# A change to a kernel

A Trainium2 kernel in raw Bass. Each change is traced through the code before it is run; then its result is given, and at the end why.

## The inputs

From the reference program:

~~~python
kernel_name = 'mk_adj_preln_d1_adj_256_1eaeac'
_drawn_inputs = setup_inputs
def setup_inputs(seed: int = 0):
    np.random.seed(seed)
    _w = jnp.asarray
    def _rec_inputs():
        import jax
        import jax.numpy as jnp
        _gk = jax.random.key(seed)
        x = -0.0005207 + 1.001 * jax.random.normal(jax.random.fold_in(_gk, 1), (8, 2048, 256), jnp.float32)
        _w = (1.0 + jnp.arange(2048, dtype=jnp.float32)) ** -0.5
        _w = _w / _w.mean()
        _pij = jnp.clip(0.00390625 * _w[:, None] * _w[None, :], 0.0, 1.0)
        _a = jax.random.uniform(jax.random.fold_in(_gk, 2), (8, 2048, 2048)) < _pij
        adj = _a.astype(jnp.int32)
        return x, adj
    x, adj = _rec_inputs()
    def _L0_gnn_setup():
        import jax, jax.numpy as jnp
        import numpy as np
        B, N, D = (8, 1024, 256)
        H, HO = (4, 64)
        T = 5
        NEG = -1000000000.0
        EPS = 1e-06
        key = jax.random.key(seed)
        ks = jax.random.split(key, 6)
        nodes_embed = jax.random.normal(ks[0], (B, N, D), dtype=jnp.float32)
        node_adj = jax.random.randint(ks[1], (B, N, N), 0, T + 1)
        W = jax.random.normal(ks[2], (H, D, HO), dtype=jnp.float32) * (1.0 / np.sqrt(D))
        a_src = jax.random.normal(ks[3], (H, T, HO), dtype=jnp.float32) * 0.1
        a_dst = jax.random.normal(ks[4], (H, T, HO), dtype=jnp.float32) * 0.1
        bias = jnp.zeros((H, HO), dtype=jnp.float32)
        ln_gamma = jnp.ones((H, HO), dtype=jnp.float32)
        ln_beta = jnp.zeros((H, HO), dtype=jnp.float32)
        return {'nodes_embed': nodes_embed, 'node_adj': node_adj, 'W': W, 'a_src': a_src, 'a_dst': a_dst, 'bias': bias, 'ln_gamma': ln_gamma, 'ln_beta': ln_beta}
    _L0_gnn_all = _L0_gnn_setup()
    _L0_gnn_in = {k: v for k, v in _L0_gnn_all.items() if k in ('W', 'a_src', 'a_dst', 'bias', 'ln_gamma', 'ln_beta', )}
    del _L0_gnn_all
    return {
        "x": x,
        "adj": adj,
        "L0_gnn_W": _L0_gnn_in["W"],
        "L0_gnn_a_src": _L0_gnn_in["a_src"],
        "L0_gnn_a_dst": _L0_gnn_in["a_dst"],
        "L0_gnn_bias": _L0_gnn_in["bias"],
        "L0_gnn_ln_gamma": _L0_gnn_in["ln_gamma"],
        "L0_gnn_ln_beta": _L0_gnn_in["ln_beta"],
    }
def setup_inputs(seed=0):
    import zlib
    import numpy as np
    out = dict(_drawn_inputs(seed))
    spreads = {'L0_gnn_bias': (0.0, 0.1), 'L0_gnn_ln_gamma': (1.0, 0.2), 'L0_gnn_ln_beta': (0.0, 0.1)}
    factors = {}
    for name, (base, spread) in spreads.items():
        noise = np.random.default_rng([zlib.crc32(name.encode()), seed]).standard_normal(out[name].shape)
        drawn = base * np.exp(spread * noise) if base else spread * noise
        out[name] = jnp.asarray(drawn.astype(out[name].dtype))
    for name, factor in factors.items():
        out[name] = (out[name] * factor).astype(out[name].dtype)
    return out
~~~

## The kernel

This version passes the check below. Parts that the changes do not touch are left out, as marked.

~~~python
from contextlib import ExitStack
import concourse.bass as bass
from concourse import mybir
P = 128
HEADS, HEAD_DIM, TYPES = 4, 64, 5
DIM = HEADS * HEAD_DIM
KC = DIM // P
AUG = HEAD_DIM + 1
PROJ = 2 * HEADS * TYPES
SRC, DST = 0, HEADS * TYPES
UNIT_TILES = 4
UNIT = UNIT_TILES * P
# ... lines 13 to 17 left out
def done(n):
    return n + START + 1
def freed(n, depth):
    return n + START + 1 - depth
def wait_apart(engine, semaphore, value, passed):
    engine.wait_ge(semaphore, value)
    engine.sem_inc(passed, 1)
def in_pairs(rows):
    return rows.rearrange("(g p e) c -> p g e c", p=P, e=2)
def tile_pairs(sbuf):
    return sbuf.rearrange("p (g e) c -> p g e c", e=2)
# ... lines 29 to 37 left out
def build(nc, x, adj, W, a_src, a_dst, bias, gamma, beta, out):
    batches, nodes, _ = x.shape
    tiles = nodes // P
    all_tiles = batches * tiles
    units = all_tiles // UNIT_TILES
    groups = tiles // 4
    x_rows = x.rearrange("b n d -> (b n) d")
    adj_rows = adj.rearrange("b n m -> (b n) m")
    out_rows = out.rearrange("b n d -> (b n) d")
    h_dram = nc.dram_tensor("h_rows", (batches * nodes, HEADS * AUG), F32).ap()
    uv_dram = nc.dram_tensor("uv_rows", (batches * HEADS * P, tiles * 4 * AUG), F16).ap()
# ... lines 49 to 54 stand in the diff
        def sb(stack, name, shape, dt):
            return stack.enter_context(nc.sbuf_tensor(name, shape, dt))
        def ps(stack, name, shape, dt):
            return stack.enter_context(nc.psum_tensor(name, shape, dt))
        def sem(stack, name):
            return stack.enter_context(nc.semaphore(name))
        eps_row = sb(keep, "eps_row", [1, P], BF16)
        ident32 = sb(keep, "ident32", [P, P], F32)
        bias_b = sb(keep, "bias_b", [P, DIM], F32)
        gamma_b = sb(keep, "gamma_b", [P, DIM], F32)
        beta_b = sb(keep, "beta_b", [P, DIM], F32)
        rho = sb(keep, "rho", [P, all_tiles, HEADS], F32)
        neg_d = sb(keep, "neg_d", [P, batches * HEADS * tiles], F32)
        eps = sb(keep, "eps", [P, 2], F32)
        extremes = sb(keep, "extremes", [P, 3, HEADS], F32)
        any_edge = sb(keep, "any_edge", [P, 2, UNIT // 2], I32)
        verdict = sb(keep, "verdict", [P, 1], I32)
# ... lines 72 to 78 stand in the diff
            stats = sb(early, "stats", [P, tiles, 6], F32)
            x_loaded = [sem(early, f"x_loaded{q}") for q in (0, 1)]
            setup_block(nc, sb, ps, sem, W, a_src, a_dst, bias, gamma, beta, wx, eps_row, ident32,
                        bias_b, gamma_b, beta_b, eps, extremes, any_edge, x_rows, xt, x_loaded,
# ... lines 83 to 92 stand in the diff
def setup_block(nc, sb, ps, sem, W, a_src, a_dst, bias, gamma, beta, wx, eps_row, ident32,
                bias_b, gamma_b, beta_b, eps, extremes, any_edge, x_rows, xt, x_loaded, stats):
    tiles = xt[0].shape[1]
    with ExitStack() as s:
# ... lines 97 to 104 left out
        with nc.Block() as block:
            @block.sync
            def _(sp):
                for h in range(HEADS):
                    sp.dma_start(wx[:, :, h * HEAD_DIM:(h + 1) * HEAD_DIM],
                                 W[h].rearrange("(k p) e -> p k e", p=P)).then_inc(loaded, 16)
                last_batch = x_rows[x_rows.shape[0] - tiles * P:, :]
                sp.dma_start(tile_pairs(xt[0][:]), in_pairs(last_batch)).then_inc(x_loaded[0], 16)
                sp.wait_ge(a_clear, 1)
                for first, a in ((SRC, a_src), (DST, a_dst)):
                    for h in range(HEADS):
                        row, col = (h % 2) * HEAD_DIM, first + h * TYPES
                        with nc.allow_non_contiguous_dma(reason="1280 numbers, once"):
                            sp.dma_start(a_t[row:row + HEAD_DIM, h // 2, col:col + TYPES],
                                         a[h].rearrange("t e -> e t")).then_inc(a_loaded, 16)
                for row, to in ((bias, bias_b), (gamma, gamma_b), (beta, beta_b)):
                    flat = row.rearrange("h e -> (h e)").rearrange("(o n) -> o n", o=1)
                    sp.dma_start(to[:, :], flat.to_broadcast([P, DIM])).then_inc(broadcast, 16)
                sp.wait_ge(broadcast, 48)
            @block.gpsimd
            def _(pool):
                nc.gpsimd.memset(a_t[:], 0.0).then_inc(a_clear, 1)
                nc.gpsimd.memset(eps[:, 0:1], LN_EPS)
                nc.gpsimd.memset(eps[:, 1:2], HEAD_EPS)
                nc.gpsimd.memset(extremes[:], 0.0)
                nc.gpsimd.memset(any_edge[:], 0)
# ... lines 131 to 154 left out
            def _(dve):
                dve.wait_ge(transposed, 1)
                nc.vector.tensor_copy(w_t[:], w_ps[:]).then_inc(w_ready, 1)
                dve.wait_ge(x_loaded[0], 16)
                for t in range(tiles):
                    nc.vector.bn_stats(stats[:, t, :], xt[0][:, t, :])
                dve.wait_ge(projected, 1)
# ... lines 162 to 174 stand in the diff
        score = [sb(s, f"score{q}", [P, tiles, PROJ], F32) for q in (0, 1)]
        scoreT = [sb(s, f"scoreT{q}", [PROJ, span], F32) for q in (0, 1)]
        mean_var = sb(s, "mean_var", [P, tiles, 2], F32)
# ... lines 178 to 180 left out
        normed = [sb(s, f"normed{i}", [P, DIM], F32) for i in range(4)]
# ... lines 182 to 189 left out
        batch_max = sb(s, "batch_max", [P, 3, HEADS], F32)
        pair_max = sb(s, "pair_max", [P, pairs, HEADS], F32)
        t_ps = [ps(s, f"t_ps{i}", [P, KC, 2 * P], F32) for i in (0, 1)]
# ... lines 193 to 199 stand in the diff
        t_copied, h_made, h_copied = sem(s, "t_copied"), sem(s, "h_made"), sem(s, "h_copied")
        e_copied, sT_made, sT_copied = sem(s, "e_copied"), sem(s, "sT_made"), sem(s, "sT_copied")
        pairs_added, sum_made, sum_copied = (sem(s, "pairs_added"), sem(s, "sum_made"),
# ... lines 203 to 208 left out
        sum_stored, passed = sem(s, "sum_stored"), sem(s, "passed")
# ... lines 210 to 231 left out
        with nc.Block() as block:
            @block.gpsimd
            def _(pool):
                for one in (stats_done, mv_done, dev_done, rstd_done, shift_done, normed_done,
# ... lines 236 to 238 left out
                    pool.sem_inc(one, START)
                for one in (*x_loaded, *rows_stored, *uv_stored, sum_stored, *at_loaded):
                    pool.sem_inc(one, 16 * START)
                nc.gpsimd.memset(hsum[:, 0, :], float(span))
                nc.gpsimd.memset(hsum[:, 1, :], 0.0)
                for q in (0, 1):
                    last = nc.gpsimd.memset(haug[q][:, :, :, HEAD_DIM:AUG], 1.0)
                last.then_inc(ones_made, 1)
# ... lines 247 to 251 left out
                def slots(b, q):
                    if not is_at(b, batches):
                        cast_unit(nc, pool, adj_rows, edge_dram, edge_cast, b, q)
                    for t in range(tiles):
                        at_lo = lagging(b, q, t, HI_LAG, tiles)
                        if at_lo:
# ... lines 258 to 263 stand in the diff
                def load(b, q):
                    rows = in_pairs(x_rows[bass.ds(at(b) * span, span), :])
                    sp.dma_start(tile_pairs(xt[q][:]), rows).then_inc(x_loaded[q], 16)
                def store_uv(b, g):
                    wait_apart(sp, lo_done, done(tiles * b + 4 * g + 3), passed)
                    cols = slice(16 * g * AUG, 16 * (g + 1) * AUG)
                    four = uv_dram[bass.ds(at(b) * (HEADS * P), HEADS * P), cols]
# ... lines 271 to 273 left out
                def store_rows(b, q):
                    rows = bass.ds(at(b) * span, span)
                    wait_apart(sp, h_copied, done(tiles * b + tiles - 1), passed)
                    sp.dma_start(in_pairs(h_dram[rows, :]),
                                 tile_pairs(haug[q][:].rearrange("p t h e -> p t (h e)"))
                                 ).then_inc(rows_stored[q], 16)
                    wait_apart(sp, e_copied, done(tiles * b + tiles - 1), passed)
                    sp.dma_start(in_pairs(score_dram[rows, :]), tile_pairs(score[q][:])
                                 ).then_inc(rows_stored[q], 16)
                    wait_apart(sp, sT_copied, done(groups * b + groups - 1), passed)
                    sp.dma_start(scoreT_dram[:, rows], scoreT[q][:]).then_inc(rows_stored[q], 16)
                def store_sum(b):
                    wait_apart(sp, sum_copied, done(b), passed)
                    sp.dma_start(hsum_dram[bass.ds(at(b), 1), :], hsum[:].rearrange("o l c -> o (l c)")
                                 ).then_inc(sum_stored, 16)
                def slots(b, q):
                    if not (is_at(b, batches - 1) or is_at(b, batches)):
                        wait_apart(sp, normed_done, done(tiles * b - 1), passed)
                        load(b + 1, 1 - q)
                    if is_at(b, batches):
                        for k in range(groups):
                            sp.wait_ge(edge_cast[k % 2], 16 * (k // 2 + 1))
                            turn_unit(sp, edge_dram, at_bytes, at_loaded, k, k)
                    if not is_at(b, 0):
                        store_uv(b - 1, 0)
                        store_rows(b - 1, 1 - q)
                        store_uv(b - 1, 1)
# ... lines 301 to 306 stand in the diff
                for g in range(groups):
                    sp.wait_ge(uv_stored[g], 16 * (START + batches))
                sp.wait_ge(sum_stored, 16 * (START + batches))
            @block.scalar
            def _(act):
                def take_deviation(b):
                    act.wait_ge(mv_done, done(b))
                    act.wait_ge(rstd_done, freed(b, 1))
                    nc.scalar.activation(deviation[:], mean_var[:, :, 1], ACT.Sqrt,
                                         bias=eps[:, 0:1]).then_inc(dev_done, 1)
                def norm(b, q, t):
# ... lines 318 to 320 left out
                    nc.scalar.activation(normed[t % 4][:], xt[q][:, t, :], ACT.Relu,
                                         scale=rstd[q][:, t:t + 1], bias=shift[q][:, t:t + 1]
                                         ).then_inc(normed_done, 1)
                def copy_h(b, q, t):
# ... lines 325 to 327 left out
                    nc.scalar.activation(
                        haug[q][:, t, :, 0:HEAD_DIM],
                        h_ps[t % 4][:, 0:DIM].rearrange("p (h e) -> p h e", h=HEADS),
# ... lines 331 to 338 left out
                def exponentials(b, q, t):
                    act.wait_ge(e_copied, done(tiles * b + t + 3))
                    act.wait_ge(whole_done, freed(tiles * b + t + 3, tiles))
                    for first, scale, to in (
                            (DST, 1.0, u_exp[:, t:t + 4, :]), (DST, 0.01, v_exp[:, t:t + 4, :]),
                            (SRC, 0.99, rho[:, bass.ds(at(b) * tiles + t, 4), :])):
# ... lines 345 to 422 left out
            def _(dve):
                def take_stats(b, q, t):
                    if t == 0:
                        dve.wait_ge(x_loaded[q], 16 * done(b // 2))
# ... lines 427 to 429 left out
                def take_mean_var(b, t):
                    wait_apart(dve, stats_done, done(groups * b + t // 4), passed)
# ... lines 432 to 435 left out
                def invert_deviation(b, q):
                    dve.wait_ge(dev_done, done(b))
                    dve.wait_ge(normed_done, freed(tiles * b, tiles + 1))
                    nc.vector.reciprocal(rstd[q][:], deviation[:]).then_inc(rstd_done, 1)
                def take_shift(b, q):
                    dve.wait_ge(rstd_done, done(b))
# ... lines 442 to 456 left out
                def add_pairs(b, q):
                    wait_apart(dve, t_copied, done(pairs * b + pairs - 1), passed)
# ... lines 459 to 466 left out
                def make_uv(b, q, t):
                    if is_at(b, 0) and t == 0:
                        dve.wait_ge(ones_made, 1)
# ... lines 470 to 488 left out
                def take_sum(b):
                    dve.wait_ge(sum_made, done(b))
                    dve.wait_ge(sum_stored, 16 * (b + START))
                    nc.vector.tensor_copy(heads_of(hsum[:, 0, :])[:, :, 0:HEAD_DIM],
                                          heads_of(sum_ps[0:1, 0:DIM])).then_inc(max_done, 1)
                def take_sum_lo(b):
                    dve.wait_ge(max_done, done(3 * b + 1))
                    nc.vector.tensor_tensor(heads_of(hsum[:, 1, :])[:, :, 0:HEAD_DIM],
                                            heads_of(sum_ps[0:1, 0:DIM]),
                                            heads_of(hsum[:, 0, :])[:, :, 0:HEAD_DIM],
                                            ALU.subtract).then_inc(sum_copied, 1)
                def take_batch_max(b, q):
                    dve.wait_ge(e_copied, done(tiles * b + tiles - 1))
                    dve.wait_ge(max_done, done(3 * b - 1))
                    wait_apart(dve, pair_max_done, done(pairs * b + pairs - 1), passed)
                    nc.vector.tensor_scalar(
                        neg_d[:, bass.ds(at(b) * (HEADS * tiles), HEADS * tiles)].rearrange(
# ... lines 506 to 556 left out
                dve.sem_inc(stats_done, groups)
                for g in range(groups):
                    take_mean_var(0, 4 * g)
# ... lines 560 to 565 stand in the diff
    rows = bass.ds(k * UNIT, UNIT)
    nc.gpsimd.dma_start(edge_dram[rows, :].bitcast(F8), adj_rows[rows, :]).then_inc(edge_cast[parity], 16)
def turn_unit(sp, edge_dram, at_bytes, at_loaded, k, slot):
    sp.dma_start_transpose(at_bytes[slot][:].bitcast(U16),
# ... lines 570 to 576 stand in the diff
    passes = heads * slots
    chunks, halves = tiles // 4, 2
    half_tiles = tiles // halves
# ... lines 580 to 585 stand in the diff
        other = [sb(s, f"other{i}", [P, tiles // 2, 2 * UNIT], U8) for i in (0, 1)]
        uv = [sb(s, f"uv{i}", [P, tiles, 2 * COLS], F16) for i in (0, 1)]
        lone = [sb(s, f"lone{i}", [1, 2, 2, AUG], F16) for i in (0, 1)]
        s_row = [sb(s, f"s_row{i}", [P, span], F32) for i in (0, 1)]
# ... lines 590 to 592 left out
        y = sb(s, "y", [P, tiles, DIM], F32)
# ... lines 594 to 597 left out
        o = sb(s, "o", [P, tiles, HEAD_DIM], F32)
        scaled = sb(s, "scaled", [P, tiles, HEAD_DIM], F32)
        stat = sb(s, "stat", [P, 4, tiles], F32)
        m_ps = [ps(s, f"m_ps{i}", [P, UNIT_TILES, 512], F32) for i in (0, 1)]
        uv_loaded = [sem(s, f"uv_loaded{i}") for i in (0, 1)]
        s_loaded = [sem(s, f"s_loaded{i}") for i in (0, 1)]
        h_loaded, x_loaded, y_stored = sem(s, "h_loaded"), sem(s, "x_in_loaded"), sem(s, "y_stored")
        passed, pe_passed = sem(s, "passed"), sem(s, "pe_passed")
# ... lines 606 to 610 left out
        v_copied = sem(s, "v_copied")
        rden_done, weighted, biased = sem(s, "rden_done"), sem(s, "weighted"), sem(s, "biased")
        h_used, summed, centred = sem(s, "h_used"), sem(s, "summed"), sem(s, "centred")
# ... lines 614 to 620 stand in the diff
            cols = row[:, h * HEAD_DIM:(h + 1) * HEAD_DIM]
            return cols.unsqueeze(1).to_broadcast([P, tiles, HEAD_DIM])
        def of_node(pairs_of_tiles, j):
            return pairs_of_tiles[:, j // 2, :].rearrange("p (i e) -> p i e", e=2)[:, :, j % 2]
        def tile_of(bytes_of_unit, j, it):
            rows = of_node(bytes_of_unit[:].bitcast(F8), j)[:, it // 2 * 2 * P:(it // 2 + 1) * 2 * P]
            return rows.rearrange("p (m o) -> p m o", o=2)[:, :, it % 2]
        def half_words(bytes_of_unit, m):
            return bytes_of_unit[:, m * half_tiles // 2:(m + 1) * half_tiles // 2, :].bitcast(I32)
        with nc.Block() as block:
            @block.gpsimd
# ... lines 632 to 648 stand in the diff
                    return in_pairs(dram[bass.ds(b * span, span), :])
                def load_scores(b, h, q):
                    row = SRC + h * TYPES
                    cols = bass.ds(b * span, span)
                    sp.dma_start(s_row[q][:], scoreT_dram[row:row + 1, cols].to_broadcast([P, span])
                                 ).then_inc(s_loaded[q], 16)
                def load_uv(b, h, q):
                    rows = uv_dram[bass.ds((HEADS * b + h) * P, P), :]
# ... lines 657 to 664 stand in the diff
                    wait_apart(sp, y_done, done(HEADS * b + HEADS - 1), passed)
                    sp.dma_start(batch_rows(out_rows, b), tile_pairs(y[:])).then_inc(y_stored, 16)
                def head_window(b, h, last):
                    n, q = HEADS * b + h, h % 2
                    if not (last and h == HEADS - 1):
                        wait_apart(sp, half_used, done(halves * slots * n - 1), passed)
                        load_uv(b + (h + 1) // HEADS, (h + 1) % HEADS, 1 - q)
                    if not (last and h >= HEADS - 2):
                        wait_apart(sp, bits_done, done(chunks * n + chunks - 1), passed)
                        load_scores(b + (h + 2) // HEADS, (h + 2) % HEADS, q)
                    if h == 0 and not is_first(b):
                        wait_apart(sp, h_used, done(n - 1), passed)
                        load_h(b)
                    if h == 1 and not is_first(b):
# ... lines 679 to 684 stand in the diff
                            wait_apart(sp, checked, done(slots * n + u), passed)
                            k = slots * (b + 1) + u
                            wait_apart(sp, edge_cast[u % 2], 16 * (k // 2 + 1), passed)
                            turn_unit(sp, edge_dram, at, at_loaded, k, u)
# ... lines 689 to 704 left out
                sp.wait_ge(y_stored, 16 * (START + batches))
            @block.scalar
            def _(act):
                def take_neg(b, h, n):
# ... lines 709 to 711 left out
                    nc.scalar.activation(neg_now[q][:], neg_d[:, bass.ds(first, tiles)], ACT.Copy
                                         ).then_inc(neg_ready, 1)
                def compare(n, q, j):
                    if j == 0:
                        act.wait_ge(s_loaded[q], 16 * done(n // 2))
# ... lines 717 to 719 left out
                    one = nc.scalar.activation(of_node(bits[q][:].bitcast(I8), j), s_row[q][:], ACT.Sign,
                                               scale=-1.0, bias=neg_now[q][:, j:j + 1])
                    if j % 4 == 3:
                        one.then_inc(bits_done, 1)
# ... lines 724 to 728 left out
                def square(n):
                    act.wait_ge(centred, done(n))
                    nc.scalar.activation(scaled[:], o[:], ACT.Square).then_inc(squared, 1)
                def head_deviation(n):
                    act.wait_ge(var_done, done(n))
                    nc.scalar.activation(stat[:, 2, :], stat[:, 1, :], ACT.Sqrt, bias=eps[:, 1:2],
                                         scale=1.0 / HEAD_DIM).then_inc(dev_done, 1)
# ... lines 736 to 772 left out
            def _(pe):
                def one_pass(p, n, q, u):
                    if u == 0:
                        wait_apart(pe, uv_loaded[q], 32 * (n // 2 + 1) + 16 * START, pe_passed)
# ... lines 777 to 797 left out
            def _(dve):
                def first_bits_by_dve():
                    dve.wait_ge(s_loaded[0], 16 * done(0))
# ... lines 801 to 826 left out
                def evacuate(p, b, u, h):
# ... lines 828 to 830 left out
                    for it in range(UNIT_TILES):
                        sums = m_ps[u % 2][:, it, :]
                        last = nc.vector.scalar_tensor_tensor(
                            out=parts[:, it, :, :].rearrange("p l e -> p (l e)"), in0=sums[:, 0:COLS],
                            scalar=rho_now[:, UNIT_TILES * u + it, h:h + 1], in1=v_part[u % 2][:, it, :],
                            op0=ALU.mult, op1=ALU.add)
                    last.then_inc(evacuated, 1)
                def fold(p, n, u):
# ... lines 839 to 841 left out
                    nc.vector.tensor_tensor(num[:, UNIT_TILES * u:UNIT_TILES * (u + 1), :], parts[:, :, 0, :],
                                            parts[:, :, 1, :], ALU.add).then_inc(folded, 1)
                def invert_sums(n):
                    dve.wait_ge(folded, done(slots * n + slots - 1))
                    nc.vector.reciprocal(rden[:], num[:, :, HEAD_DIM]).then_inc(rden_done, 1)
                def weigh(n):
                    dve.wait_ge(rden_done, done(n))
                    dve.wait_ge(scale_done, done(n - 1))
                    nc.vector.tensor_tensor(o[:], num[:, :, 0:HEAD_DIM], over(rden[:]), ALU.mult
                                            ).then_inc(weighted, 1)
                def add_bias(n, h):
                    dve.wait_ge(weighted, done(n))
                    nc.vector.tensor_tensor(o[:], o[:], row_of_head(bias_b, h), ALU.add).then_inc(biased, 1)
                def relu_add_h(n, b, h):
                    dve.wait_ge(biased, done(n))
                    if h == 0:
                        dve.wait_ge(h_loaded, 16 * done(b))
                    nc.vector.scalar_tensor_tensor(
                        out=o[:], in0=o[:], scalar=0.0, in1=h_own[:, :, h * AUG:h * AUG + HEAD_DIM],
                        op0=ALU.max, op1=ALU.add).then_inc(h_used, 1)
                def head_sum(n):
                    dve.wait_ge(h_used, done(n))
                    nc.vector.tensor_reduce(stat[:, 0, :], o[:], axis=AX.X, op=ALU.add).then_inc(summed, 1)
                def centre(n):
                    dve.wait_ge(summed, done(n))
                    nc.vector.scalar_tensor_tensor(out=o[:], in0=over(stat[:, 0, :]), scalar=1.0 / HEAD_DIM,
                                                   in1=o[:], op0=ALU.mult, op1=ALU.subtract
                                                   ).then_inc(centred, 1)
                def variance(n):
                    dve.wait_ge(squared, done(n))
                    nc.vector.tensor_reduce(stat[:, 1, :], scaled[:], axis=AX.X, op=ALU.add
                                            ).then_inc(var_done, 1)
                def invert_deviation(n):
                    dve.wait_ge(dev_done, done(n))
                    nc.vector.reciprocal(stat[:, 3, :], stat[:, 2, :]).then_inc(rstd_done, 1)
                def scale(n):
                    dve.wait_ge(rstd_done, done(n))
                    nc.vector.scalar_tensor_tensor(out=scaled[:], in0=o[:], scalar=-1.0,
                                                   in1=over(stat[:, 3, :]), op0=ALU.mult,
                                                   op1=ALU.mult).then_inc(scale_done, 1)
                def times_gamma(n, b, h):
                    dve.wait_ge(scale_done, done(n))
                    nc.vector.tensor_tensor(scaled[:], scaled[:], row_of_head(gamma_b, h), ALU.mult
                                            ).then_inc(gamma_done, 1)
                def add_to_y(n, b, h):
                    cols = y[:, :, h * HEAD_DIM:(h + 1) * HEAD_DIM]
# ... lines 888 to 899 stand in the diff
                    p, q = slots * n + u, h % 2
                    before = not (first and h == 0)
                    two_before = not (first and h <= 1)
# ... lines 903 to 908 left out
                    b2, h2 = b - (h <= 1), (h - 2) % HEADS
                    mask_half(p, n, q, u, 0)
                    if u == 1 and two_before:
                        times_gamma(n - 2, b2, h2)
# ... lines 913 to 920 stand in the diff
                    other_half(p, u, 1)
                    check_quarter(p, u, h)
                    if u == 0 and two_before:
                        invert_deviation(n - 2)
                        scale(n - 2)
                    if u == 1 and two_before:
                        add_to_y(n - 2, b2, h2)
# ... lines 928 to 953 left out
                evacuate(passes - 1, batches - 1, slots - 1, HEADS - 1)
                fold(passes - 1, n, slots - 1)
# ... lines 956 to 962 stand in the diff
                centre(n)
                variance(n)
                invert_deviation(n)
# ... lines 966 to 972 stand in the diff
        top_byte = sb(s, "top_byte", [P, 1], F32)
        most = sb(s, "most", [P, 3, HEADS], F32)
# ... lines 975 to 977 left out
        with nc.Block() as block:
            @block.vector
            def _(dve):
                nc.vector.tensor_reduce(byte[:], any_edge[:].bitcast(U8), axis=AX.XY, op=ALU.max
# ... lines 982 to 987 left out
                nc.vector.tensor_scalar(good[:, 4, :], top_byte[:].to_broadcast([P, HEADS]),
# ... lines 989 to 994 left out
            def _(pool):
                pool.wait_ge(summed, 1)
                nc.gpsimd.partition_all_reduce(most[:].rearrange("p a h -> p (a h)"),
                                               extremes[:].rearrange("p a h -> p (a h)"), P,
                                               bass.bass_isa.ReduceOp.max)
                nc.gpsimd.partition_all_reduce(top_byte[:], byte[:], P, bass.bass_isa.ReduceOp.max
                                               ).then_inc(reduced, 1)
def general_block(nc, sb, ps, sem, batches, tiles, all_tiles, x_rows, adj_rows, out_rows, h_dram,
                  score_dram, scoreT_dram, ident32, bias_b, gamma_b, beta_b, eps, verdict):
    span = tiles * P
    with ExitStack() as s:
        edge = sb(s, "g_edge", [P, span], I32)
        target = sb(s, "g_target", [P, TYPES, span], F32)
        match = sb(s, "g_match", [P, span], F32)
        weight = sb(s, "g_weight", [P, span], F32)
        probs_t = sb(s, "g_probs_t", [P, tiles, P], F32)
        h_head = sb(s, "g_h_head", [P, tiles, HEAD_DIM], F32)
        source = sb(s, "g_source", [P, PROJ], F32)
        h_own = sb(s, "g_h_own", [P, DIM], F32)
        x_own = sb(s, "g_x_own", [P, DIM], F32)
# ... lines 1015 to 1017 left out
        o = sb(s, "g_o", [P, DIM], F32)
        sq = sb(s, "g_sq", [P, DIM], F32)
# ... lines 1020 to 1024 left out
        turned, turned_copied, product_done = (sem(s, "g_turned"), sem(s, "g_turned_copied"),
                                               sem(s, "g_product_done"))
        head_done, var_done, dev_done = sem(s, "g_head_done"), sem(s, "g_var_done"), sem(s, "g_dev_done")
        y_done, y_stored, chain = sem(s, "g_y_done"), sem(s, "g_y_stored"), sem(s, "g_chain")
# ... lines 1029 to 1031 left out
        def over_head(t):
            return t.unsqueeze(2).to_broadcast([P, HEADS, HEAD_DIM])
        with nc.Block() as block:
            @block.sync
            def _(sp):
                wrong = sp.value_load(verdict[0:1, 0:1], min_val=0, max_val=1)
                with sp.If(wrong > 0):
                    for one in (head_done, product_done):
                        sp.sem_inc(one, 1)
                    sp.sem_inc(y_stored, 16)
                    with sp.Fori(0, all_tiles) as n:
                        rows = bass.ds(n * P, P)
                        b = n // tiles
                        sp.wait_ge(y_stored, 16 * n + 16)
                        for to, row in ((edge, adj_rows), (source, score_dram), (x_own, x_rows)):
                            sp.dma_start(to[:], row[rows, :]).then_inc(own_loaded, 16)
                        sp.dma_start(by_head(h_own), h_dram[rows, :].rearrange(
                            "p (h e) -> p h e", h=HEADS)[:, :, 0:HEAD_DIM]).then_inc(own_loaded, 16)
                        for h in range(HEADS):
                            sp.wait_ge(head_done, HEADS * n + h + 1)
                            first = DST + h * TYPES
                            sp.dma_start(target[:], scoreT_dram[first:first + TYPES,
                                                                bass.ds(b * span, span)]
                                         .rearrange("(o t) n -> o t n", o=1)
                                         .to_broadcast([P, TYPES, span])).then_inc(head_loaded, 16)
# ... lines 1057 to 1059 left out
                        sp.wait_ge(y_done, n + 1)
                        sp.dma_start(out_rows[rows, :], o[:]).then_inc(y_stored, 16)
                    sp.wait_ge(y_stored, 16 * all_tiles + 16)
                sp.nop()
            @block.scalar
            def _(act):
                wrong = act.value_load(verdict[0:1, 0:1], min_val=0, max_val=1)
                with act.If(wrong > 0):
                    with act.Fori(0, all_tiles) as n:
                        for h in range(HEADS):
# ... lines 1070 to 1072 left out
                            act.wait_ge(turned, HEADS * n + h + 1)
                            for quarter in range(tiles // 4):
                                cols = slice(4 * quarter, 4 * quarter + 4)
                                last = nc.scalar.activation(probs_t[:, cols, :], t_ps[:, cols, :], ACT.Copy)
                            last.then_inc(turned_copied, 1)
                        act.wait_ge(var_done, n + 1)
                        nc.scalar.activation(hstat[:, 2, :], hstat[:, 1, :], ACT.Sqrt, bias=eps[:, 1:2],
                                             scale=1.0 / HEAD_DIM).then_inc(dev_done, 1)
                act.nop()
            @block.tensor
            def _(pe):
                wrong = pe.value_load(verdict[0:1, 0:1], min_val=0, max_val=1)
                with pe.If(wrong > 0):
                    with pe.Fori(0, all_tiles) as n:
                        for h in range(HEADS):
# ... lines 1088 to 1091 left out
                            last.then_inc(turned, 1)
# ... lines 1093 to 1102 left out
            def _(dve):
# ... lines 1104 to 1106 left out
                with dve.If(wrong > 0):
                    with dve.Fori(0, all_tiles) as n:
# ... lines 1109 to 1149 left out
                        nc.vector.tensor_reduce(hstat[:, 1, :], by_head(sq), axis=AX.X, op=ALU.add
                                                ).then_inc(var_done, 1)
                        dve.wait_ge(dev_done, n + 1)
# ... lines 1153 to 1157 left out
                        nc.vector.tensor_tensor(o[:], o[:], x_own[:], ALU.add).then_inc(y_done, 1)
# ... lines 1159 to 1178 left out
~~~

## The check

Each version is built for the chip and then run in the instruction-level simulator with its race detector on. The run must end, and the outputs must be finite and agree with the reference within bounds. A version can fail by a data race, a semaphore race, a deadlock, NaN or inf, wrong values, a read of memory that it has not written, or a refusal by the build. The simulator fills memory that was never written with NaN and refuses most reads of bytes that still belong to an earlier tile.

## Change 1, to the kernel above

~~~diff
--- before.py
+++ after.py
@@ -49,6 +49,8 @@
     score_dram = nc.dram_tensor("score_rows", (batches * nodes, PROJ), F32).ap()
     scoreT_dram = nc.dram_tensor("score_cols", (PROJ, batches * nodes), F32).ap()
     edge_dram = nc.dram_tensor("edge_pairs", (batches * nodes, nodes // 2), U16).ap()
+    xb_dram = nc.dram_tensor("x_and_beta", (batches * nodes, DIM), F32).ap()
+    betas_dram = nc.dram_tensor("betas", (nodes, DIM), F32).ap()
     hsum_dram = nc.dram_tensor("h_sum", (batches, 2 * HEADS * AUG), F16).ap()
     keep = ExitStack()
     with keep:
@@ -72,7 +74,9 @@
         at = [sb(keep, f"at{u}", [P, tiles // 2, 2 * UNIT], U8) for u in range(groups)]
         at_loaded = [sem(keep, f"at_loaded{u}") for u in range(groups)]
         edge_cast = [sem(keep, f"edge_cast{i}") for i in (0, 1)]
+        beta_added = sem(keep, "beta_added")
         turned = (edge_dram, at, at_loaded, edge_cast)
+        shifted = (xb_dram, betas_dram, beta_added)
         with ExitStack() as early:
             wx = sb(early, "wx", [P, KC, DIM + PROJ], F32)
             xt = [sb(early, f"xt{q}", [P, tiles, DIM], F32) for q in (0, 1)]
@@ -83,10 +87,10 @@
                         stats)
             rows_block(nc, sb, ps, sem, batches, tiles, groups, x_rows, adj_rows, wx, ident32, rho,
                        neg_d, eps, extremes, h_dram, uv_dram, score_dram, scoreT_dram, hsum_dram,
-                       xt, stats, x_loaded, turned)
+                       xt, stats, x_loaded, turned, beta, shifted)
         edges_block(nc, sb, ps, sem, batches, tiles, units, x_rows, adj_rows, out_rows,
                     h_dram, uv_dram, scoreT_dram, hsum_dram, eps_row, bias_b, gamma_b, beta_b,
-                    rho, neg_d, eps, any_edge, turned)
+                    rho, neg_d, eps, any_edge, turned, shifted)
         verdict_block(nc, sb, ps, sem, extremes, any_edge, verdict)
         general_block(nc, sb, ps, sem, batches, tiles, all_tiles, x_rows, adj_rows, out_rows, h_dram,
                       score_dram, scoreT_dram, ident32, bias_b, gamma_b, beta_b, eps, verdict)
@@ -162,13 +166,14 @@
                 nc.vector.tensor_copy(wx[:, :, DIM:DIM + PROJ], v_ps[:, :, 0:PROJ])
 def rows_block(nc, sb, ps, sem, batches, tiles, groups, x_rows, adj_rows, wx, ident32, rho, neg_d,
                eps, extremes, h_dram, uv_dram, score_dram, scoreT_dram, hsum_dram, xt, stats, x_loaded,
-               turned):
+               turned, beta, shifted):
     pairs = tiles // 2
     steps = batches // 2
     span = tiles * P
     COPY_LAG, ACROSS_LAG, EXP_LAG, HI_LAG = 4, 7, 9, 13
     PRODUCT_LAG, SCORE_LAG, SUM_LAG, UV_LAG = 1, 2, 3, 5
     edge_dram, at_bytes, at_loaded, edge_cast = turned
+    xb_dram, betas_dram, beta_added = shifted
     WHOLES = 8
     with ExitStack() as s:
         haug = [sb(s, f"haug{q}", [P, tiles, HEADS, AUG], F32) for q in (0, 1)]
@@ -193,7 +198,7 @@
         h_ps = [ps(s, f"h_ps{i}", [P, 512], F32) for i in range(4)]
         sT_ps = ps(s, "sT_ps", [P, 4 * P], F32)
         sum_ps = ps(s, "sum_ps", [P, 512], F32)
-        ones_made = sem(s, "ones_made")
+        ones_made, first_rows = sem(s, "ones_made"), sem(s, "first_rows")
         stats_done, mv_done, dev_done = sem(s, "stats_done"), sem(s, "mv_done"), sem(s, "dev_done")
         rstd_done, shift_done = sem(s, "rstd_done"), sem(s, "shift_done")
         normed_done, transposed = sem(s, "normed_done"), sem(s, "transposed")
@@ -258,6 +263,9 @@
                             split_lo(*at_lo)
                 for b in range(batches):
                     slots(b, b % 2)
+                    if b == batches // 2:
+                        pool.wait_ge(first_rows, 32)
+                        add_betas(nc, xb_dram, betas_dram, beta_added, 0, span)
                 slots(batches, 0)
             @block.sync
             def _(sp):
@@ -301,6 +309,10 @@
                         store_sum(b - 1)
                         for g in range(2, groups):
                             store_uv(b - 1, g)
+                flat = beta.rearrange("h e -> (h e)").rearrange("(o n) -> o n", o=1)
+                sp.dma_start(betas_dram[:, :], flat.to_broadcast([span, DIM])).then_inc(first_rows, 16)
+                sp.dma_start(by_partition(xb_dram[0:span, :]), by_partition(x_rows[0:span, :])
+                             ).then_inc(first_rows, 16)
                 all_batches(sp, slots)
                 for q in (0, 1):
                     sp.wait_ge(rows_stored[q], 16 * (START + STORES * steps))
@@ -560,6 +572,11 @@
                 invert_deviation(0, 0)
                 take_shift(0, 0)
                 all_batches(dve, slots)
+def by_partition(rows):
+    return rows.rearrange("(p t) c -> p (t c)", p=P)
+def add_betas(nc, xb_dram, betas_dram, beta_added, b, span):
+    nc.gpsimd.dma_start(by_partition(xb_dram[b * span:(b + 1) * span, :]), by_partition(betas_dram),
+                        accum_op=ALU.add, max_dma_last_dim=8192).then_inc(beta_added, 16)
 def cast_unit(nc, pool, adj_rows, edge_dram, edge_cast, k, parity):
     if k >= 2:
         pool.wait_ge(edge_cast[parity], 16 * (k // 2))
@@ -570,7 +587,7 @@
                            edge_dram[bass.ds(k * UNIT, UNIT), :]).then_inc(at_loaded[slot], 16)
 def edges_block(nc, sb, ps, sem, batches, tiles, units, x_rows, adj_rows, out_rows,
                 h_dram, uv_dram, scoreT_dram, hsum_dram, eps_row, bias_b, gamma_b, beta_b,
-                rho, neg_d, eps, any_edge, turned):
+                rho, neg_d, eps, any_edge, turned, shifted):
     span = tiles * P
     slots = tiles // UNIT_TILES
     heads = batches * HEADS
@@ -580,6 +597,7 @@
     COLS = 2 * AUG
     CASTS_AHEAD = 8
     edge_dram, at, at_loaded, edge_cast = turned
+    xb_dram, betas_dram, beta_added = shifted
     with ExitStack() as s:
         bits = [sb(s, f"bits{i}", [P, tiles // 2, 2 * span], U8) for i in (0, 1)]
         mask = [sb(s, f"mask{i}", [P, tiles // 2, 2 * UNIT], U8) for i in (0, 1)]
@@ -614,7 +632,7 @@
         squared, var_done, dev_done = sem(s, "squared"), sem(s, "var_done"), sem(s, "dev_done")
         rstd_done, scale_done, gamma_done = (sem(s, "rstd_done"), sem(s, "scale_done"),
                                              sem(s, "gamma_done"))
-        y_added, y_done = sem(s, "y_added"), sem(s, "y_done")
+        y_done, x_copied = sem(s, "y_done"), sem(s, "x_copied")
         def over(t):
             return t.unsqueeze(2).to_broadcast([P, tiles, HEAD_DIM])
         def row_of_head(row, h):
@@ -632,17 +650,21 @@
             def _(pool):
                 for one in (neg_ready, rho_ready, bits_done, masks_done, others_done, half_used, checked,
                             v_copied, evacuated, folded, rden_done, weighted, biased, h_used, summed, centred,
-                            squared, var_done, dev_done, rstd_done, scale_done, gamma_done, y_added, y_done):
+                            squared, var_done, dev_done, rstd_done, scale_done, gamma_done, y_done):
                     pool.sem_inc(one, START)
-                for one in (*uv_loaded, *s_loaded, h_loaded, x_loaded, y_stored):
+                for one in (*uv_loaded, *s_loaded, h_loaded, x_loaded, y_stored, x_copied):
                     pool.sem_inc(one, 16 * START)
                 for i in (0, 1):
                     last = nc.gpsimd.memset(lone[i][:], 0.0)
                 last.then_inc(sums_clear, 1)
-                for n in range(units - CASTS_AHEAD):
+                for n in range(units - HEADS):
                     if n > 0:
                         pool.wait_ge(centred, done(n - 1))
-                    cast_unit(nc, pool, adj_rows, edge_dram, edge_cast, n + CASTS_AHEAD, n % 2)
+                    if n < units - CASTS_AHEAD:
+                        cast_unit(nc, pool, adj_rows, edge_dram, edge_cast, n + CASTS_AHEAD, n % 2)
+                    if n % HEADS == 2:
+                        pool.wait_ge(x_copied, 16 * done(n // HEADS))
+                        add_betas(nc, xb_dram, betas_dram, beta_added, n // HEADS + 1, span)
             @block.sync
             def _(sp):
                 def batch_rows(dram, b):
@@ -657,8 +679,13 @@
                     sp.dma_start(uv[q][:].rearrange("p t c -> p (t c)"), rows).then_inc(uv_loaded[q], 16)
                     sums = hsum_dram[bass.ds(b, 1), :].rearrange("o (l h e) -> o h l e", l=2, h=HEADS)
                     sp.dma_start(lone[q][:, 1, :, :], sums[:, h, :, :]).then_inc(uv_loaded[q], 16)
+                def copy_x(b):
+                    rows = bass.ds(b * span, span)
+                    sp.dma_start(by_partition(xb_dram[rows, :]), by_partition(x_rows[rows, :])
+                                 ).then_inc(x_copied, 16)
                 def load_x(b):
-                    sp.dma_start(tile_pairs(y[:]), batch_rows(x_rows, b)).then_inc(x_loaded, 16)
+                    wait_apart(sp, beta_added, 16 * (b + 1), passed)
+                    sp.dma_start(tile_pairs(y[:]), batch_rows(xb_dram, b)).then_inc(x_loaded, 16)
                 def load_h(b):
                     sp.dma_start(tile_pairs(h_own[:]), batch_rows(h_dram, b)).then_inc(h_loaded, 16)
                 def store_y(b):
@@ -679,6 +706,8 @@
                         store_y(b - 1)
                         wait_apart(sp, y_stored, 16 * (b + START), passed)
                         load_x(b)
+                    if h == 1 and not last:
+                        copy_x(b + 1)
                     if h == HEADS - 1 and not last:
                         for u in range(slots):
                             wait_apart(sp, others_done, done(halves * (slots * n + u) + halves - 1), passed)
@@ -888,12 +917,7 @@
                     if h == 0:
                         dve.wait_ge(x_loaded, 16 * done(b))
                     dve.wait_ge(gamma_done, done(n))
-                    nc.vector.tensor_tensor(cols, cols, scaled[:], ALU.add).then_inc(y_added, 1)
-                def add_beta(n, h):
-                    cols = y[:, :, h * HEAD_DIM:(h + 1) * HEAD_DIM]
-                    dve.wait_ge(y_added, done(n))
-                    nc.vector.tensor_tensor(cols, cols, row_of_head(beta_b, h), ALU.add
-                                            ).then_inc(y_done, 1)
+                    nc.vector.tensor_tensor(cols, cols, scaled[:], ALU.add).then_inc(y_done, 1)
                 def turn(b, h, u):
                     first = isinstance(b, int) and b == 0
                     n = HEADS * b + h
@@ -913,8 +937,6 @@
                     if u >= 2 or before:
                         evacuate(p - 2, bg, ug, hg)
                     mask_half(p, n, q, u, 1)
-                    if u == 2 and two_before:
-                        add_beta(n - 2, h2)
                     other_half(p, u, 0)
                     if u >= 2 or before:
                         fold(p - 2, n if u >= 2 else n - 1, ug)
@@ -956,7 +978,6 @@
                 invert_sums(n)
                 add_to_y(n - 1, batches - 1, HEADS - 2)
                 weigh(n)
-                add_beta(n - 1, HEADS - 2)
                 add_bias(n, HEADS - 1)
                 relu_add_h(n, batches - 1, HEADS - 1)
                 head_sum(n)
@@ -966,7 +987,6 @@
                 scale(n)
                 times_gamma(n, batches - 1, HEADS - 1)
                 add_to_y(n, batches - 1, HEADS - 1)
-                add_beta(n, HEADS - 1)
 def verdict_block(nc, sb, ps, sem, extremes, any_edge, verdict):
     with ExitStack() as s:
         byte = sb(s, "byte", [P, 1], F32)
~~~

### Trace

**Step 1. The hunks in order.**
- `build`: two DRAM tensors, `xb_dram` (16384 x 256 F32) and `betas_dram` (2048 x 256 F32); a kept semaphore `beta_added`; the tuple `shifted`.
- The calls pass `beta` and `shifted`.
- `rows_block`: signature, unpacking and the semaphore `first_rows`.
- `rows_block` Pool: after `slots(4, 0)`, a wait for 32 and `add_betas(..., 0, span)`.
- `rows_block` SP: before `all_batches`, one DMA fills `betas_dram` and one copies batch 0 of x to `xb_dram`.
- New helpers `by_partition` and `add_betas`.
- `edges_block`: `y_added` goes and `x_copied` comes, preset to `16 * START`.
- Its Pool loop runs 28 trips instead of 24, with adds at `n % HEADS == 2`.
- SP: `copy_x`, a wait in `load_x`, and a source change to `xb_dram`.
- DVE: `add_beta` and its three calls go; `add_to_y` now increments `y_done`.

Here batches = 8, tiles = 16, span = 2048, units = 32 and slots = 4.

**Step 2. Shapes and values of the new DRAM data.** `flat` is [1, 256] in (h e) order, broadcast to [2048, 256], so each row of `betas_dram` is beta. `by_partition` makes [128, 4096] from 2048 rows on both sides of each copy and each add. That is row-major order cut evenly, so element (row, c) meets (row, c). `load_x` reads the same bytes through `in_pairs`, a view of the same row numbering, as before from `x_rows`. y starts as x + beta, and `add_to_y` adds `scaled` per head. The column order h*64+e equals that of `row_of_head`. The sum is the same apart from rounding order.

**Step 3. Is the accumulating DMA legal?** It is issued from `nc.gpsimd`, and the Trainium skill's DMA page ties accumulation to the software path, which is this one. All operands are F32, so there is no cast. A row is 16384 bytes; `max_dma_last_dim=8192` bounds the pieces. If the unit is bytes, a piece is 2048 floats. The unit is not printed, and the builder's treatment of it cannot be read here. The destination names each element once. The broadcast fill has a repeated source only; its descriptors are 1 KiB runs, a few hundred per engine at most, far from 65,535.

**Step 4. Batch 0.** SP issues both DMAs with `then_inc(first_rows, 16)`, and nothing else increments that semaphore. Only both complete make 32, which is what Pool waits for. The add then reads `betas_dram` and reads and writes rows 0..2047 of `xb_dram`, both landed. SP issues them before its loop and waits for nothing first, so Pool cannot stick there. `b` in Pool's loop is a Python integer, so `b == batches // 2` is decided once, at b = 4. `beta_added` reaches 16 from 0; it has no START preset, and its waits, `16 * (b + 1)`, have no START either.

**Step 5. Later batches, counts.** In the edges block n = 2, 6, ..., 26 gives `n // HEADS + 1` = 1..7. The waits are `16 * done(0)` to `16 * done(6)`, that is 16*(START+1) to 16*(START+7). `copy_x(b + 1)` runs for h = 1 and b = 0..6, seven copies over a preset of 16*START. The copy for batch 1 meets n = 2, batch 4 meets n = 14, batch 7 meets n = 26. Casts stop at n = 23, with k = 31, the last unit. `centred` is awaited to done(26), which heads up to 31 supply.

**Step 6. Can two DMAs in flight share a semaphore?** The skill warns that a partial count from a later DMA can satisfy an earlier wait. For `x_copied`: in the window (b, h=1), SP calls `load_x(b)` before `copy_x(b + 1)`. At b = 1 `load_x` waits `beta_added` >= 32, and the add of batch 1 was issued only after `x_copied` reached 16*(START+1). So copy 1 is complete before copy 2 is issued; b = 4 behaves alike. For `beta_added`: add 2 needs copy 2, which SP issues after waiting for 32, the end of add 1. Add 1 needs copy 1, issued in window (0, 1). Is add 0 complete by then? `load_x(0)` is not in the printed window, since `not is_first(b)` excludes it. It must be called among the omitted SP lines to supply `done(0)` of `x_loaded`, and where it stands is not printed. A load before the windows waits for 16 and closes it. Add 0 is in any case issued half-way through the rows block.

**Step 7. Data order on `xb_dram`.** Batch b+1 is copied by SP, added to by Pool after the copy's full count, then loaded after the add's full count. Different batches touch disjoint rows. `betas_dram` is only read after step 4. The y buffer keeps its guard: `wait_apart(sp, y_stored, ...)` stands before `load_x(b)`.

**Step 8. Does a cycle form?** SP in window (b, 1) waits for Pool's trip n = 4b-2. That trip needs `centred` of head 4b-3, copy b from window (b-1, 1), and casts already ordered. At b = 1 this is head 1, copy 1 and Pool's n = 2. Head 4b-3 needs no y of batch b. DVE first needs `load_x(b)` at turn 4b+2. In the other direction, the turning in window (b, 3) needs units 4b+4..4b+7, cast at n = 4b-4..4b-1. The trip n = 4b-1 lies after the add of 4b-2, whose copy was issued in batch b-1. It therefore never waits for a later window. At b = 7, `load_x(7)` needs n = 26, which needs head 25's centre and copy 7 from batch 6. No cycle closes.

**Step 9. `y_done` after the removal.** It rises once per head as before: the calls of `add_to_y` are the turns' `add_to_y(n - 2)` plus the tail's n-1 and n, matching the removed calls. `store_y` waits for done(4b+3), on the last head of the batch. Earlier heads' adds are earlier on the same FIFO, so that count covers all four column ranges. The preset list holds `y_done` and no longer names `y_added`; no printed waiter of `y_added` remains.

**Step 10. What else did the removed wait fence?** `add_beta` waited for `y_added`, so it also proved that `add_to_y` had finished reading `scaled`. The next writer is ACT's `square(n)`, which waits for `centred`. In the tail, `add_to_y(n - 1)` comes before `weigh`, `add_bias`, `relu_add_h`, `head_sum` and `centre(n)`. These chain through completion waits: `add_bias` waits `weighted`, whose producer is behind the add in the queue. The skill describes VectorE as strict FIFO, and the kernel's evacuation signals four instructions by `last.then_inc(evacuated, 1)`. A later completion therefore covers the earlier read. In the turns, the placement of `centre(n-1)` is partly omitted; the chain of the same functions carries the same order. On DVE, the `scaled` operand of `add_to_y` is still waited for by `gamma_done`.

**Step 11. Remaining operands.** `beta_b` stays in use by the general block. No SBUF or PSUM grows. Three semaphores come and one goes. `wait_apart` accepts register expressions such as `16 * (b + START)`, and `16 * (b + 1)` is of that kind.

**Step 12. Weighing.** No fault follows from the printed lines. The riskiest new access is Pool's read-modify-write of `xb_dram` beside SP's copies and loads, closed by `pool.wait_ge(x_copied, 16 * done(n // HEADS))` and `wait_apart(sp, beta_added, 16 * (b + 1), passed)`. What remains is the builder's acceptance of the DRAM-to-DRAM accumulate and the hidden place of `load_x(0)`. The forecast is a pass.

Verdict before the run: it passes the check (chance of passing: 84 in 100).

### Result

The version passed the check. It also gave the right result on a Trainium2 chip.

## Why change 1 passed

A near version failed with a semaphore race:

~~~text
SemaphoreRace: Pool (I-4430) increments semaphore 106:beta_added from 112 to 128 and is not ordered after SP (I-4616)'s wait for it >= 112, which can be met by Pool (I-4420) (incremented it to 112) and also by this update: on hardware the wait may pass after either.
~~~

From that version to this one:

~~~diff
--- before.py
+++ after.py
@@ -663,5 +663,5 @@
                     if n < units - CASTS_AHEAD:
                         cast_unit(nc, pool, adj_rows, edge_dram, edge_cast, n + CASTS_AHEAD, n % 2)
-                    if n % HEADS == 1:
+                    if n % HEADS == 2:
                         pool.wait_ge(x_copied, 16 * done(n // HEADS))
                         add_betas(nc, xb_dram, betas_dram, beta_added, n // HEADS + 1, span)
@@ -703,10 +703,10 @@
                         wait_apart(sp, h_used, done(n - 1), passed)
                         load_h(b)
-                    if h == 0 and not last:
-                        copy_x(b + 1)
                     if h == 1 and not is_first(b):
                         store_y(b - 1)
                         wait_apart(sp, y_stored, 16 * (b + START), passed)
                         load_x(b)
+                    if h == 1 and not last:
+                        copy_x(b + 1)
                     if h == HEADS - 1 and not last:
                         for u in range(slots):
~~~

The easiest thing to break is the count on `beta_added`. All eight adds share this semaphore, and SP waits on it in `load_x` with `wait_apart(sp, beta_added, 16 * (b + 1), passed)`. The increment of add b+1 must be ordered after that wait, or after the increments that the wait counts.

Pool issues add b+1 only after `pool.wait_ge(x_copied, 16 * done(n // HEADS))`, which needs copy b+1. In this version SP calls `copy_x(b + 1)` after `load_x(b)` in the same window, so the increment is ordered after the wait.

The near version issued that copy at `h == 0`, ahead of `load_x(b)` at `h == 1`. Its message fits b = 6. SP waits for >= 112, add 6 raises the count to 112, and add 7 raises it from 112 to 128 with nothing ordering it after the wait or after add 6's increment.

The skill's DMA page gives the chip's reason: engines finish independently, so a later DMA's increments can fill an earlier wait. The race rule itself is in the message.

The move from `n % HEADS == 1` to `== 2` places the add one trip later. By the printed lines the swapped calls alone order the pair; that split was not run.

The trace in hindsight. The forecast was right. Step 6 decided it: "add 2 needs copy 2, which SP issues after waiting for 32" is exactly the order that the near version lacked.

Step 12 names the two waits as closing the riskiest access. They order the data, but both also stand in the near version, so by themselves they do not order the count.

Step 6 rested on the unseen place of `load_x(0)`, step 3 on the builder's handling of `max_dma_last_dim`, step 10 partly on omitted turn lines, and step 11 on `wait_apart` accepting expressions. The pass settles that the build accepts the accumulate and that no race was reported for batch 0. The chip result agrees for the values.

To carry over. When successive DMAs increment one semaphore and another engine waits for intermediate counts, check that whatever releases the next DMA is ordered after the wait for the previous count, or after the increments that this wait counts. A wait on the data's own copy is not enough if that copy is issued before the counting wait and nothing orders the next DMA after the previous one's completion.
